# A change to a kernel

A Trainium2 kernel in raw Bass. Each change is traced through the code before it is run; then its result is given, and at the end why.

## The inputs

From the reference program:

~~~python
kernel_name = 'mk_gnn_resnorm_d4_gnn_r16_982e66'
~~~

The reference program's inputs, by name, type and shape:

~~~text
x: float32 [3125, 128]
src: int32 [103125]
dst: int32 [103125]
edge_type_3: int32 [103125]
L0_gnn_W: float32 [3, 128, 128]
L0_gnn_a_src: float32 [3, 128]
L0_gnn_a_dst: float32 [3, 128]
L0_gnn_b: float32 [3, 128]
L1_gnn_g_in: float32 [128]
L1_gnn_be_in: float32 [128]
L1_gnn_w1: float32 [128, 256]
L1_gnn_b1: float32 [256]
L1_gnn_g1: float32 [256]
L1_gnn_be1: float32 [256]
L1_gnn_w2: float32 [256, 128]
L1_gnn_b2: float32 [128]
L1_gnn_g2: float32 [128]
L1_gnn_be2: float32 [128]
L2_gnn_W: float32 [3, 128, 128]
L2_gnn_att_src: float32 [3, 4, 32]
L2_gnn_att_dst: float32 [3, 4, 32]
L2_gnn_bias: float32 [3, 128]
L2_gnn_rel_w: float32 [3]
L3_gnn_wq: float32 [128, 128]
L3_gnn_bq: float32 [128]
L3_gnn_wk: float32 [128, 128]
L3_gnn_bk: float32 [128]
L3_gnn_wv: float32 [128, 128]
L3_gnn_bv: float32 [128]
L3_gnn_wo: float32 [128, 128]
L3_gnn_bo: float32 [128]
L3_gnn_w1: float32 [128, 512]
L3_gnn_b1: float32 [512]
L3_gnn_w2: float32 [512, 128]
L3_gnn_b2: float32 [128]
L3_gnn_g1: float32 [128]
L3_gnn_be1: float32 [128]
L3_gnn_g2: float32 [128]
L3_gnn_be2: float32 [128]
~~~

## The kernel

This version passes the check below. Parts that the changes do not touch are left out, as marked.

~~~python
from contextlib import ExitStack
import concourse.bass as bass
from concourse import mybir
F32 = mybir.dt.float32
F16 = mybir.dt.float16
BF16 = mybir.dt.bfloat16
I32 = mybir.dt.int32
U32 = mybir.dt.uint32
ALU = mybir.AluOpType
ACT = mybir.ActivationFunctionType
AX = mybir.AxisListType
N = 3125
P = 125
NB = N // P
D = 128
PAD = 128
ROWS = 128
E = 103125
CH = P
NCH = E // CH
R = 3
DG = 5
# ... lines 23 to 25 left out
SUB = 25
# ... lines 27 to 29 left out
STAGES = 3
EPS = 1e-5
ROUND = 12582912.0
class Chain:
    def __init__(self, eng, sem, base=0):
        self.eng, self.sem, self.n, self.base = eng, sem, 0, base
    def __call__(self, ins):
        self.n += 1
        ins.then_inc(self.sem, 1)
        self.eng.wait_ge(self.sem, self.base + self.n)
# ... lines 40 to 43 left out
def ready_first(eng, *values):
    for value in values:
        eng.compute_val(value)
# ... lines 47 to 52 left out
        sb = lambda name, shape, dt: ctx.enter_context(nc.sbuf_tensor(name, shape, dt))
# ... lines 54 to 57 left out
        top = sb("subtop", [P, NCH // SUB], F32)
# ... lines 59 to 67 left out
        rows = sb("rows_of", [P, DG], U32)
# ... lines 69 to 257 left out
        sb = lambda name, shape, dt: ctx.enter_context(nc.sbuf_tensor(name, shape, dt))
# ... lines 259 to 427 left out
def batch_norm(nc, K, S, tag, z, out, g=None, b=None, relu=False, rows=None, bias=None):
    with ExitStack() as ctx:
        sb = lambda name, shape, dt: ctx.enter_context(nc.sbuf_tensor(tag + name, shape, dt))
        st = sb("st", [D, 7, 6], F32)
        mv = sb("mv", [D, 2], F32)
        sc = sb("sc", [D, 2], F32)
        own, rstd, turned, filled_v, filled_a = (S(tag + "_" + n) for n in
                                                 ("own", "rstd", "turned", "filledv", "filleda"))
        with nc.Block() as block:
            def bank(eng, m):
                eng.wait_ge(turned, min(4 * m + 4, NB))
                w = min(500, N - 500 * m)
                return z[:, 500 * m:500 * m + w], K.ps[:, m, 0:w]
# ... lines 441 to 484 left out
def rows_norm(nc, K, S, tag, x, cols=None, dst=None, store=None):
    PIECES = ((0, 12), (12, 20), (20, NB))
    by_act = lambda k: k < 16 or k == 24
    with ExitStack() as ctx:
        sb = lambda name, shape, dt: ctx.enter_context(nc.sbuf_tensor(tag + name, shape, dt))
        st = sb("st", [P, NB, 6], F32)
        mv = sb("mv", [P, NB, 2], F32)
        shift = sb("shift", [P, NB], F32)
        summed, own, known, rstd, scaled, by_a, by_v, turned, stored = (S(tag + "_" + n) for n in (
            "summed", "own", "known", "rstd", "scaled", "bya", "byv", "turned", "stored"))
# ... lines 495 to 497 left out
        with nc.Block() as block:
# ... lines 499 to 516 left out
            def _(v):
                link = Chain(v, own)
                def statistics(p):
                    k0, k1 = PIECES[p]
# ... lines 521 to 529 left out
                def scale(p):
                    k0, k1 = PIECES[p]
# ... lines 532 to 550 left out
            def _(act):
                for p, (k0, k1) in enumerate(PIECES):
                    act.wait_ge(known, p + 1)
                    act.activation(mv[:, k0:k1, 1], mv[:, k0:k1, 1], ACT.Sqrt).then_inc(rstd, 1)
                    act.wait_ge(scaled, p + 1)
                    for k in range(k0, k1):
                        if by_act(k):
                            act.activation(x[:, k], read(k), ACT.Identity, bias=shift[:, k:k + 1],
                                           scale=mv[:, k, 1:2]).then_inc(by_a, 1)
                if dst is not None:
                    for m in range(7):
                        if moved_by_act(m):
                            act.wait_ge(turned, min(4 * m + 4, NB))
                            act.activation(*column_move(m), ACT.Copy)
            if store is not None:
                @block.sync
                def _(sp):
                    rows = store.rearrange("(b p) f -> p b f", p=P)
                    for k0, k1 in PIECES:
                        sp.wait_ge(by_a, done_a(k1))
                        sp.wait_ge(by_v, k1 - done_a(k1))
                        for h in (slice(0, 112), slice(112, P)):
# ... lines 573 to 608 stand in the diff
    def exp_of_addends(self, act):
        act.wait_ge(self.tr, 2)
        act.activation(self.c[:], self.tm[:], ACT.Exp).then_inc(self.ur, 1)
    def high(self, act, q):
        s = slice(5 * q, 5 * q + 5)
        act.wait_ge(self.vals_ready, 4 * q + 4)
        act.activation(self.parts[:, s, :, 0], self.val[:, q % self.rooms].rearrange("p b h a f -> p b h (a f)"),
                       ACT.Copy).then_inc(self.part, 1)
    def factors(self, v, link):
        H, F, FH, hx, u, val, thr, gmax = self.H, self.F, D // self.H, self.hx, self.u, self.val, self.thr, self.gmax
        for q in range(5):
            v.wait_ge(self.projv, 5 * q + 5)
# ... lines 621 to 624 left out
        v.tensor_reduce(gmax[:, 0, 0:H], a_s.rearrange("p b h -> p h b"), AX.X, ALU.max).then_inc(self.mx, 1)
        v.tensor_reduce(gmax[:, 0, H:H + 1], self.piece[:], AX.X, ALU.max).then_inc(self.mx, 1)
        link(v.tensor_scalar(thr[:, 0], a_s, -1.0, None, ALU.mult))
        link(v.tensor_scalar(thr[:, 1], a_s, -STEEP, None, ALU.mult))
        v.wait_ge(self.mxr, 1)
        G = gmax[:, 1, 0:H].unsqueeze(1).to_broadcast([P, NB, H])
        v.tensor_tensor(self.asg[:], a_s, G, ALU.subtract).then_inc(self.asr, 1)
# ... lines 632 to 637 left out
        v.wait_ge(self.ur, 2)
        link(v.tensor_scalar(u[:, 2:4], u[:, 0:2], self.sv[:, 1:2], None, ALU.mult))
    def addends(self, v, link):
        H = self.H
        G = self.gmax[:, 1, 0:H].unsqueeze(1).to_broadcast([P, NB, H])
        link(v.tensor_tensor(self.t[:], self.hx[:, :, D + H:D + 2 * H], G, ALU.add))
        v.tensor_scalar(self.tm[:, :, :, 1], self.t[:], 0.8, 0.0, ALU.mult, ALU.min).then_inc(self.tr, 1)
        v.tensor_scalar(self.tm[:, :, :, 0], self.t[:], -0.8, 0.0, ALU.mult, ALU.min).then_inc(self.tr, 1)
    def values(self, v, q):
        H, FH, s = self.H, D // self.H, slice(5 * q, 5 * q + 5)
        h4 = self.hx[:, s, 0:D].rearrange("p b (h f) -> p b h f", h=H)
        ub = lambda i: self.u[:, i, s].unsqueeze(3).to_broadcast([P, 5, H, FH])
        val = self.val[:, q % self.rooms]
# ... lines 651 to 657 left out
    def low(self, v, q):
        s = slice(5 * q, 5 * q + 5)
        v.wait_ge(self.part, q + 1)
        v.tensor_tensor(self.parts[:, s, :, 1], self.val[:, q % self.rooms].rearrange("p b h a f -> p b h (a f)"),
                        self.parts[:, s, :, 0], ALU.subtract).then_inc(self.ready, 1)
@phase
def layer_one(nc, K, S, tag, k, counts, bias, degree=False, behind_stores=False):
    F, AHEAD = D + 2, 3
    VALUES_AFTER, LOW_AFTER = {1: 2, 5: 3, 10: 4}, {3: 1, 8: 2, 13: 3, 18: 4}
    HIGH_AFTER = {1: 1, 4: 2, 9: 3, 14: 4}
    TURNED_AT, FILLED_AT, STATS_AT, HALF = 8, 12, 16, 1700
    with ExitStack() as ctx:
        sb = lambda name, shape, dt: ctx.enter_context(nc.sbuf_tensor(tag + name, shape, dt))
        hx = sb("hx", [P, NB, D + 8], F32)
        Q = Scores(sb, lambda n: S(tag + "_" + n), 1, F, hx, 5)
        ad = sb("ad", [P, NB, P], F32)
        if behind_stores:
            room = K.stage[:].rearrange("p a r h d -> p (a r h d)")
            ct = room[:, 0:125 * PAD].rearrange("p (c b s d) -> p c b s d", c=5, b=5, s=5)
# ... lines 677 to 679 left out
            ct = sb("ct", [ROWS, 5, 5, 5, PAD], F16)
            sel = sb("sel", [P, 5, 2, 5, PAD], F16)
            tmp = sb("tmp", [P, 5, F], F32)
        num = sb("num", [P, 5, F], F32)
        rden = sb("rden", [P, 5], F32)
# ... lines 685 to 688 left out
        msk = sb("msk", [P, 5, 5, PAD], BF16)
        landed = [S(f"{tag}_landed{c}") for c in range(5)]
        (padded, mready, turns, below, masked, used, full, half, drained, root, divided, normed, turned, filled, rstd) = (
            S(tag + "_" + n) for n in ("padded", "mready", "turns", "below", "masked", "used", "full", "half", "drained",
                                       "root", "divided", "normed", "turned", "filled", "rstd"))
# ... lines 694 to 698 left out
        with nc.Block() as block:
# ... lines 700 to 718 left out
                def step(g, s):
                    act.wait_ge(below, 25 * g + s + 1)
                    act.sem_inc(turns, 1)
                    act.activation(msk[:, s % 5, :, 0:P], ad[:, bass.ds(5 * g, 5), 0:P], ACT.Relu,
                                   bias=Q.thr[:, 1, s, 0:1], scale=-STEEP).then_inc(mready, 1)
                def drain(g, b):
                    sums_complete(act, g, b)
                    act.wait_ge(drained, 5 * g + b + 1)
                    act.sem_inc(turns, 1)
                    act.activation(tmp[:, b], K.ps[0:P, b, 0:F], ACT.Copy,
                                   scale=Q.c[:, bass.ds(5 * g + b, 1), 0, 0]).then_inc(half, 1)
# ... lines 730 to 792 left out
                def step(g, s):
                    products(g, s)
                    rest(*((g, s - 1) if s else (g - 1, NB - 1)))
                def drain(g, b):
                    sums_complete(v, g, b)
                    v.wait_ge(half, 5 * g + b + 1)
                    if degree:
                        v.tensor_copy(K.dinv[:, bass.ds(5 * g + b, 1)], K.ps[0:P, b, F - 1:F])
                        v.tensor_copy(K.dinv2[:, bass.ds(5 * g + b, 1)], K.ps[0:P, b, 2 * F - 1:2 * F])
                    v.scalar_tensor_tensor(num[:, b], K.ps[0:P, b, F:2 * F], Q.c[:, bass.ds(5 * g + b, 1), 0, 1],
                                           tmp[:, b], ALU.mult, ALU.add).then_inc(drained, 1)
                def divide(g):
                    v.wait_ge(drained, 5 * g + 10)
                    v.reciprocal(rden[:], num[:, :, D]).then_inc(divided, 1)
                    v.wait_ge(divided, 2 * g + 1)
                    v.tensor_scalar(rden[:], rden[:], Q.top[:], None, ALU.mult).then_inc(divided, 1)
                    v.wait_ge(divided, 2 * g + 2)
                    v.wait_ge(turned, g + 1)
                    v.tensor_tensor(z[:], num[:, :, 0:D], rden[:].unsqueeze(2).to_broadcast([P, 5, D]), ALU.mult
                                    ).then_inc(normed, 1)
# ... lines 813 to 869 left out
            def _(pe):
                Q.project(pe, K, k)
                for m in range(7):
                    w = min(500, N - 500 * m)
                    pe.wait_ge(Q.projv, (NB - 1 - m) // 7 * 7 + m + 1)
                    pe.matmul(K.ps[0:P, m, 0:w], K.wext[:, k, D + 1:D + 2].to_broadcast([D, P]),
                              K.zT[:, 500 * m:500 * m + w], start=True, stop=True).then_inc(Q.adp, 1)
                pe.sem_inc(used, 25)
                pe.sem_inc(turned, 1)
# ... lines 879 to 884 left out
                def turn(g, first):
                    for s in range(NB):
                        if s == TURNED_AT and not first:
                            turn_back(g - 1)
                        if s % 5 == 0:
                            pe.wait_ge(landed[s // 5], 16 * g + 16)
                            if first:
                                pe.wait_ge(Q.ready, s // 5 + 1)
                        pe.wait_ge(masked, 25 * g + s + 1)
                        for b in range(5):
                            if s == 0:
                                if first:
                                    pe.wait_ge(Q.adt, b + 1)
                                pe.wait_ge(drained, 5 * g + b + 1)
                                pe.matmul(K.ps[:, b, 0:2 * F], K.zeros[0:P, 0:128], K.zeros[0:P, 0:2 * F], start=True,
                                          stop=True)
                            for a in range(2):
                                for p in range(2):
                                    ins = pe.matmul(K.ps[:, b, a * F:(a + 1) * F], sel[:, s % 5, a, b],
                                                    Q.mv[:, s, (2 * p + a) * F:(2 * p + a + 1) * F],
                                                    start=False, stop=False, skip_group_check=True)
                            if s == NB - 1 and b < 4:
                                ins.then_inc(full, 1)
                        ins.then_inc(used, 1)
                turn(0, True)
                with pe.Fori(1, 5) as g:
# ... lines 911 to 928 stand in the diff
        spread = K.ps[0:P].rearrange("p (h k) f -> p h (k f)", h=H)[:, :, 0:5 * PAD].rearrange("p h (b d) -> p h b d", d=PAD)
        ROUNDS = [(5 + 4 * m, 5 + m % 3) for m in range(5)]
# ... lines 931 to 1136 stand in the diff
        self.piece = sb(tag + "piece", [P, 5], F32)
        self.m = sb(tag + "m", [P, 2], F32)
        self.factor = sb(tag + "factor", [P, 1], F32)
        self.own, self.greatest, self.known, self.scaling, self.part, self.ready = (S(tag + "_" + n) for n in (
            "own", "greatest", "known", "scaling", "part", "ready"))
    def greatest_of(self, v, q):
        return v.tensor_reduce(self.piece[:, q:q + 1], self.val[:, 5 * q:5 * q + 5], AX.XY, ALU.max,
                               apply_absolute_value=True)
    def factors(self, v, link):
        m, factor = self.m, self.factor
        v.tensor_reduce(m[:, 0:1], self.piece[:], AX.X, ALU.max).then_inc(self.greatest, 1)
        v.wait_ge(self.known, 1)
        link(v.tensor_scalar(m[:, 1:2], m[:, 1:2], TINY, None, ALU.max))
        link(v.reciprocal(factor[:], m[:, 1:2]))
        v.tensor_scalar(factor[:], factor[:], TOP, None, ALU.mult).then_inc(self.scaling, 1)
        v.tensor_scalar(self.span, m[:, 1:2], 1.0 / TOP, None, ALU.mult).then_inc(self.scaling, 1)
    def over_partitions(self, pool):
        pool.wait_ge(self.greatest, 1)
        pool.partition_all_reduce(self.m[:, 1:2], self.m[:, 0:1], P, bass.bass_isa.ReduceOp.max).then_inc(self.known, 1)
    def high(self, act, q):
        s = slice(5 * q, 5 * q + 5)
        act.wait_ge(self.scaling, 1)
        act.activation(self.parts[:, s, 0, 0:D], self.val[:, s], ACT.Copy, scale=self.factor[:]).then_inc(self.part, 1)
    def low(self, v, q):
        s = slice(5 * q, 5 * q + 5)
        v.wait_ge(self.scaling, 2)
        v.wait_ge(self.part, q + 1)
        v.scalar_tensor_tensor(self.parts[:, s, 1, 0:D], self.val[:, s], self.factor[:], self.parts[:, s, 0, 0:D],
                               ALU.mult, ALU.subtract).then_inc(self.ready, 1)
@phase
def gather_rows(nc, K, S, tag, ct, parts, span, rows, terms=None):
    made, taken, used, full, drained = (S(tag + "_" + n) for n in ("made", "taken", "used", "full", "drained"))
    landed = [S(f"{tag}_landed{c}") for c in range(5)]
    with ExitStack() as ctx:
        sb = lambda name, shape, dt: ctx.enter_context(nc.sbuf_tensor(name, shape, dt))
        Q = Split(sb, S, tag, rows, parts, span)
        with nc.Block() as block:
# ... lines 1174 to 1189 left out
            def _(pe):
# ... lines 1191 to 1203 left out
                def turn(g, first):
# ... lines 1205 to 1259 left out
    W = D + 1
    H, DH = 8, 16
# ... lines 1262 to 1265 left out
        sb = lambda name, shape, dt: ctx.enter_context(nc.sbuf_tensor(tag + name, shape, dt))
# ... lines 1267 to 1272 left out
        (turned, moved, used, drained, cleared, own, mult, red, centred, exped, turns) = (S(tag + "_" + n) for n in (
            "turned", "moved", "used", "drained", "cleared", "own", "mult", "red", "centred", "exped", "turns"))
        made, taken, unit = (S(tag + "_" + n) for n in ("made", "taken", "unit"))
        landed = [S(f"{tag}_landed{g}") for g in range(5)]
        Q = Split(sb, S, tag + "q", qkv[:, :, D:2 * D], parts, span)
# ... lines 1278 to 1456 left out
STEEP = 1.0e8
# ... lines 1458 to 1466 left out
ROW_QKV = 3 * D + 3
NROW = ROW_QKV + 3 * D
class Names:
    pass
def build(nc, args, out):
    K = Names()
    K.src_in, K.dst_in, K.typ_in = (args[n] for n in ("src", "dst", "typ"))
    K.x_in, K.w_in, K.cols_in, K.rows_in = (args[n] for n in ("x_in", "w_in", "cols_in", "rows_in"))
    K.w1_in, K.w2_in, K.wq_in, K.wk_in = (args[n] for n in ("w1_in", "w2_in", "wq_in", "wk_in"))
    K.wv_in, K.wo_in, K.fw1_in, K.fw2_in = (args[n] for n in ("wv_in", "wo_in", "fw1_in", "fw2_in"))
    with ExitStack() as ctx:
        sb = lambda name, shape, dt: ctx.enter_context(nc.sbuf_tensor(name, shape, dt))
        S = lambda name: ctx.enter_context(nc.semaphore(name))
        col = lambda name, i=0: K.cols[:, COL[name] + i:COL[name] + i + 1]
        K.ps = ctx.enter_context(nc.psum_tensor("ps", [128, 8, 512], F32))
        K.counts = nc.dram_tensor("counts", [R, ROWS, NB, NB, PAD], F16)
        K.counts_all = nc.dram_tensor("counts_all", [ROWS, NB, NB, PAD], F16)
        K.edge_keys = nc.dram_tensor("edge_keys", [2 * E], F32)
        K.ad_rows = nc.dram_tensor("ad_rows", [4, NB, PAD], F32)
        K.x = sb("x", [P, NB, D], F32)
        K.zT = sb("zT", [D, N], F32)
        K.wext = sb("wext", [D, 6, D + 8], F32)
        K.cols = sb("cols", [D, NCOL], F32)
        K.rows = sb("rows", [128, NROW], F32)
        K.relw = sb("relw", [128, 6], F32)
        K.w1 = sb("w1", [D, 2, D], F32)
        K.w2 = sb("w2", [D, 2, D], F32)
        K.wqkv = sb("wqkv", [D, 3 * D], F32)
        K.wo = sb("wo", [D, D], F32)
        K.fw1 = sb("fw1", [D, 4, D], F32)
        K.fw2 = sb("fw2", [D, 4, D], F32)
        K.ident = sb("ident", [128, 128], F32)
        K.ident16 = sb("ident16", [128, 128], F16)
        K.zeros = sb("zeros", [ROWS, 512], BF16)
        K.dinv = sb("dinv", [P, NB], F32)
        K.dinv2 = sb("dinv2", [P, NB], F32)
        K.stored = S("stored")
        c0 = ctx.enter_context(ExitStack())
        K.stage = c0.enter_context(nc.sbuf_tensor("stage", [ROWS, STAGES, R, NB, PAD], F16))
        K.total = c0.enter_context(nc.sbuf_tensor("total", [ROWS, 2, NB, PAD], F16))
        with nc.cleanup_on_exit():
            with ExitStack() as c2:
                sb2 = lambda name, shape, dt: c2.enter_context(nc.sbuf_tensor(name, shape, dt))
# ... lines 1510 to 1525 left out
        with nc.cleanup_on_exit(), ExitStack() as c2:
            sb2 = lambda name, shape, dt: c2.enter_context(nc.sbuf_tensor(name, shape, dt))
            z = sb2("z1", [P, NB, D], F32)
            parts = sb2("parts1", [P, NB, 2, D], F16)
            span = sb2("span1", [P, 1], F32)
            ct = sb2("ct1", [ROWS, 5, 5, 5, PAD], F16)
            wide = sb2("wide1", [D, 2, N], F32)
            w1, w2 = K.w1, K.w2
            batch_norm(nc, K, "b1", K.zT, K.zT, col("g_in"), col("be_in"))
            gather_rows(nc, K, "c1", ct, parts, span[:], z[:])
            turn_to_columns(nc, K, "t2", z, K.zT)
            linear_columns(nc, K, "l1", [(wide[:, j], [(w1[:, j], K.zT)], col("b1", j), None, None) for j in range(2)])
            for j in range(2):
                batch_norm(nc, K, f"b2{j}", wide[:, j], wide[:, j], col("g1", j), col("be1", j), relu=True)
# ... lines 1540 to 1549 stand in the diff
            att = sb2("att3", [P, NB, D], F32)
            with ExitStack() as c3:
                sb3 = lambda name, shape, dt: c3.enter_context(nc.sbuf_tensor(name, shape, dt))
                qkv = sb3("qkv", [P, NB, 3 * D], F32)
                parts = sb3("parts3", [P, NB, 2, D + 1], F16)
                span = sb3("span3", [P, 1], F32)
                ct = sb3("ct3", [ROWS, 5, 5, 5, PAD], F16)
                attend_to_keys(nc, K, "c3", ct, parts, span[:], qkv, att)
            with ExitStack() as c3:
                sb3 = lambda name, shape, dt: c3.enter_context(nc.sbuf_tensor(name, shape, dt))
                wo, fw1, fw2 = K.wo, K.fw1, K.fw2
                aT = sb3("aT", [D, N], F32)
# ... lines 1562 to 1602 left out
~~~

## The check

Each version is built for the chip and then run in the instruction-level simulator with its race detector on. The run must end, and the outputs must be finite and agree with the reference within bounds. A version can fail by a data race, a semaphore race, a deadlock, NaN or inf, wrong values, a read of memory that it has not written, or a refusal by the build. The simulator fills memory that was never written with NaN and refuses most reads of bytes that still belong to an earlier tile. The race detector takes semaphore waits and drains, with what follows from them, as order. Queue order serves between TensorE's matmuls and transposes, except in the row-tile case below; on another engine it does not order a compute instruction's write after an earlier compute instruction's read, whatever the distance. It also counts as data races, when nothing orders them, two engines on one PSUM bank and 32-partition quadrant, reads included; two matmuls from different row tiles of one tiling mode into one bank and quadrant; and two Pool instructions in which different Q7 cores both read or both write the same 16 partitions, the cores being counted from each operand's start partition. A wait on an engine's compute instruction covers its earlier compute instructions. Most reads of SBUF or PSUM bytes last written under another tensor's name are refused, padding included.

## Change 1, to the kernel above

~~~diff
--- before.py
+++ after.py
@@ -573,36 +573,41 @@
                             sp.dma_start(rows[h, k0:k1], x[h, k0:k1]).then_inc(stored, 16)
                     sp.wait_ge(stored, 32 * len(PIECES))
 class Scores:
-    def __init__(self, sb, S, H, F, hx, rooms):
+    def __init__(self, sb, S, H, F, hx, rooms, like=None):
         self.H, self.F, self.W, self.sign, self.hx = H, F, D + 2 * H, 1.0 if H == 1 else -1.0, hx
         self.rooms = rooms
-        self.val = sb("val", [P, rooms, 5, H, 2, F], F32)
-        self.gmax = sb("gmax", [P, 2, H + 1], F32)
-        self.piece = sb("piece", [P, 5], F32)
-        self.asg = sb("asg", [P, NB, H], F32)
-        self.u = sb("u", [P, 4, NB, H], F32)
-        self.t = sb("t", [P, NB, H], F32)
-        self.tm = sb("tm", [P, NB, H, 2], F32)
-        self.sv = sb("sv", [P, 2], F32)
-        self.mv = sb("mv", [P, NB, (4 if H == 1 else 6) * H * F], F16)
-        self.top = sb("top", [P, 1], F32)
-        self.thr = sb("thr", [P, 2, NB, H], F32)
-        self.c = sb("c", [P, NB, H, 2], F32)
+        if like is None:
+            self.val = sb("val", [P, rooms, 5, H, 2, F], F32)
+            self.gmax = sb("gmax", [P, 2, H + 1], F32)
+            self.piece = sb("piece", [P, 5], F32)
+            self.asg = sb("asg", [P, NB, H], F32)
+            self.u = sb("u", [P, 4, NB, H], F32)
+            self.t = sb("t", [P, NB, H], F32)
+            self.tm = sb("tm", [P, NB, H, 2], F32)
+            self.sv = sb("sv", [P, 2], F32)
+            self.mv = sb("mv", [P, NB, (4 if H == 1 else 6) * H * F], F16)
+            self.top = sb("top", [P, 1], F32)
+            self.thr = sb("thr", [P, 2, NB, H], F32)
+            self.c = self.tm
+        else:
+            self.val, self.gmax, self.piece, self.asg, self.u, self.t = like.val, like.gmax, like.piece, like.asg, like.u, like.t
+            self.tm, self.sv, self.mv, self.top, self.thr, self.c = like.tm, like.sv, like.mv, like.top, like.thr, like.c
         self.parts = self.mv[:, :, 0:4 * H * F].rearrange("p b (h c f) -> p b h c f", h=H, c=2)
         (self.proj, self.projv, self.adp, self.adt, self.own, self.mx, self.mxr, self.asr, self.ur, self.tr,
          self.vals_ready, self.part, self.ready) = (
             S(n) for n in ("proj", "projv", "adp", "adt", "own", "mx", "mxr", "asr", "ur", "tr",
                                        "vals", "part", "ready"))
-    def project(self, pe, K, k):
+    def project(self, pe, K, k, bank=lambda b: b % 7, banks=7, room=lambda b: None):
         for b in range(NB):
-            if b >= 7:
-                pe.wait_ge(self.projv, b - 6)
-            pe.matmul(K.ps[0:P, b % 7, 0:self.W], K.zT[:, P * b:P * b + P], K.wext[:, k, 0:self.W],
+            if b >= banks:
+                pe.wait_ge(self.projv, b - banks + 1)
+            room(b)
+            pe.matmul(K.ps[0:P, bank(b), 0:self.W], K.zT[:, P * b:P * b + P], K.wext[:, k, 0:self.W],
                       start=True, stop=True).then_inc(self.proj, 1)
-    def move_and_exp(self, act, K):
+    def move_and_exp(self, act, K, bank=lambda b: b % 7):
         for b in range(NB):
             act.wait_ge(self.proj, b + 1)
-            act.activation(self.hx[:, b, 0:self.W], K.ps[0:P, b % 7, 0:self.W], ACT.Copy).then_inc(self.projv, 1)
+            act.activation(self.hx[:, b, 0:self.W], K.ps[0:P, bank(b), 0:self.W], ACT.Copy).then_inc(self.projv, 1)
         act.wait_ge(self.asr, 1)
         act.activation(self.u[:, 0], self.asg[:], ACT.Exp).then_inc(self.ur, 1)
         act.activation(self.u[:, 1], self.asg[:], ACT.Exp, scale=0.2).then_inc(self.ur, 1)
@@ -911,18 +916,20 @@
                     turn(g, False)
                 turn_back(4)
 @phase
-def layer_heads(nc, K, S, tag, k, counts, r):
+def layer_heads(nc, K, S, k0):
     H, F, AHEAD = 4, 33, 3
     HF = H * F
     VALUES_AFTER, LOW_AFTER = {3: 2, 8: 3, 13: 4}, {2: 1, 6: 2, 11: 3, 16: 4}
     HIGH_AFTER = {4: 2, 9: 3, 14: 4}
+    BEHIND = (0, 1, 2, 3)
+    BANK = lambda b: (b + 5) % 8
+    SPREAD_AFTER = (21, 23, 25, 25)
     by_act = lambda s: list(range(2 if s % 8 == 7 else 1, H))
     masks = [sum(len(by_act(i)) for i in range(s)) for s in range(NB + 1)]
     with ExitStack() as ctx:
-        sb = lambda name, shape, dt: ctx.enter_context(nc.sbuf_tensor(tag + name, shape, dt))
+        sb = lambda name, shape, dt: ctx.enter_context(nc.sbuf_tensor("rel" + name, shape, dt))
         hx = sb("hx", [P, NB, D + 8], F32)
-        num = hx[:].rearrange("p b f -> p (b f)")[:, 0:NB * HF].rearrange("p (b h f) -> p b h f", b=NB, h=H)
-        Q = Scores(sb, lambda n: S(tag + "_" + n), H, F, hx, 2)
+        num = sb("num", [P, 5, H, F], F32)
         ct = sb("ct", [ROWS, 5, 5, 5, PAD], F16)
         ad = sb("ad", [P, 2, H, 5 * PAD], F32)
         sel = sb("sel", [P, 5, H, 5, PAD], F16)
@@ -931,206 +938,263 @@
         adr = ad[0:H, 1].rearrange("p h d -> p (h d)")[:, 0:20 * PAD].rearrange("p (b d) -> p b d", d=PAD)
         msk = sb("msk", [P, 5, 3, 5, PAD], BF16)
         tmp = sb("tmp", [P, 2, 2 * HF], F32)
-        rden = sb("rden", [P, NB, 4], F32)
-        landed = [S(f"{tag}_landed{c}") for c in range(5)]
-        (padded, adst, ad_landed, masked, used, full, scaled, drained, mready, turns) = (
-            S(tag + "_" + n) for n in ("padded", "adst", "ad_landed", "masked", "used", "full", "scaled", "drained",
-                                       "mready", "turns"))
+        rden = sb("rden", [P, 5, H], F32)
+        x4 = K.x[:].rearrange("p b (h f) -> p b h f", h=4)
+        padded, biased = S("rel_padded"), S("rel_biased")
+        rel, Q = [], None
+        for r in range(R):
+            w = Names()
+            Q = w.Q = Scores(sb, lambda n: S(f"r{r}_{n}"), H, F, hx, 2, like=Q)
+            w.landed = [S(f"r{r}_landed{c}") for c in range(5)]
+            (w.adst, w.ad_landed, w.masked, w.used, w.full, w.scaled, w.drained, w.mready, w.turns, w.divided, w.added) = (
+                S(f"r{r}_" + n) for n in ("adst", "ad_landed", "masked", "used", "full", "scaled", "drained", "mready",
+                                          "turns", "divided", "added"))
+            rel.append(w)
         with nc.Block() as block:
             @block.gpsimd
             def _(pool):
                 pool.memset(adr[:, :, P:PAD], 0.0).then_inc(padded, 1)
                 pool.memset(sel[:, :, 0:2, :, P:PAD], 0.0).then_inc(padded, 1)
                 pool.memset(msk[:, :, :, :, P:PAD], 0.0).then_inc(padded, 1)
-                pool.wait_ge(Q.mx, 2)
-                pool.partition_all_reduce(Q.gmax[:, 1], Q.gmax[:, 0], P, bass.bass_isa.ReduceOp.max).then_inc(Q.mxr, 1)
+                for r, w in enumerate(rel):
+                    pool.wait_ge(w.Q.mx, 2)
+                    pool.partition_all_reduce(w.Q.gmax[:, 1], w.Q.gmax[:, 0], P, bass.bass_isa.ReduceOp.max).then_inc(w.Q.mxr, 1)
+                    if r == 0:
+                        pool.wait_ge(biased, 1)
+                        pool.tensor_tensor(K.x[:], K.x[:], K.rows[0:P, 0:D].unsqueeze(1).to_broadcast([P, NB, D]), ALU.add
+                                           ).then_inc(biased, 1)
             @block.sync
             def _(sp):
-                for c in range(5):
-                    sp.dma_start(ct[:, c], counts[:, 0:5, 5 * c:5 * c + 5]).then_inc(landed[c], 16)
-                sp.wait_ge(padded, 1)
-                sp.wait_ge(Q.adt, 9)
-                sp.dma_start(K.ad_rows[0:H, 5:NB], adr).then_inc(adst, 16)
-                sp.wait_ge(adst, 16)
-                with sp.Fori(1, 5) as g:
-                    slot, first = sp.snap(g % 2), sp.snap(5 * g)
-                    made, had = sp.snap(25 * g + 1), sp.snap(16 * g)
-                    ready_first(sp, slot, first, made, had)
-                    sp.wait_ge(used, made)
-                    sp.wait_ge(ad_landed, had)
-                    sp.dma_start(ad[:, bass.ds(slot, 1)].rearrange("p a h d -> p (a h) d"),
-                                 K.ad_rows[0:H, bass.ds(first, 5)].rearrange("h b d -> h (b d)").partition_broadcast(P)
-                                 ).then_inc(ad_landed, 16)
+                for r, w in enumerate(rel):
+                    used, landed, counts = w.used, w.landed, K.counts[r]
                     for c in range(5):
-                        sp.wait_ge(used, 25 * g + 5 * c + 5)
-                        sp.dma_start(ct[:, c], counts[:, bass.ds(first, 5), 5 * c:5 * c + 5]).then_inc(landed[c], 16)
+                        if r > 0:
+                            sp.wait_ge(rel[r - 1].used, 125 + 5 * c + 5)
+                        sp.dma_start(ct[:, c], counts[:, 0:5, 5 * c:5 * c + 5]).then_inc(landed[c], 16)
+                    if r == 0:
+                        sp.wait_ge(padded, 1)
+                    else:
+                        sp.wait_ge(rel[r - 1].ad_landed, 80)
+                    sp.wait_ge(w.Q.adt, 9)
+                    sp.dma_start(K.ad_rows[0:H, 5:NB], adr).then_inc(w.adst, 16)
+                    sp.wait_ge(w.adst, 16)
+                    with sp.Fori(1, 5) as g:
+                        slot, first = sp.snap(g % 2), sp.snap(5 * g)
+                        made, had = sp.snap(25 * g + 1), sp.snap(16 * g)
+                        ready_first(sp, slot, first, made, had)
+                        sp.wait_ge(used, made)
+                        sp.wait_ge(w.ad_landed, had)
+                        sp.dma_start(ad[:, bass.ds(slot, 1)].rearrange("p a h d -> p (a h) d"),
+                                     K.ad_rows[0:H, bass.ds(first, 5)].rearrange("h b d -> h (b d)").partition_broadcast(P)
+                                     ).then_inc(w.ad_landed, 16)
+                        for c in range(5):
+                            sp.wait_ge(used, 25 * g + 5 * c + 5)
+                            sp.dma_start(ct[:, c], counts[:, bass.ds(first, 5), 5 * c:5 * c + 5]).then_inc(landed[c], 16)
             @block.scalar
             def _(act):
-                act.sem_inc(ad_landed, 16)
-                def step(g, s):
-                    act.wait_ge(masked, 25 * g + s + 1)
-                    act.sem_inc(turns, 1)
-                    for n, h in enumerate(by_act(s)):
-                        act.activation(msk[:, s % 5, n, :, 0:P], ad[:, bass.ds(g % 2, 1), h]
-                                       .rearrange("p a (b d) -> p (a b) d", d=PAD)[:, :, 0:P],
-                                       ACT.Relu, bias=Q.thr[:, 1, s, h:h + 1],
-                                       scale=-STEEP).then_inc(mready, 1)
-                Q.move_and_exp(act, K)
-                for h in range(H):
-                    act.wait_ge(Q.adp, h + 1)
-                    act.activation(ad[:, 0, h].rearrange("p (b d) -> p b d", d=PAD)[:, :, 0:P], spread[:, h, :, 0:P],
-                                   ACT.Copy).then_inc(Q.adt, 1)
-                Q.high(act, 0)
-                Q.exp_of_addends(act)
-                Q.high(act, 1)
-                act.wait_ge(Q.adt, 4)
-                for s in range(NB):
-                    step(0, s)
-                    if s in HIGH_AFTER:
-                        Q.high(act, HIGH_AFTER[s])
-                    if s < 5:
-                        b0, bank = ROUNDS[s]
-                        act.wait_ge(Q.adp, 5 + s)
-                        act.activation(adr[:, b0 - 5:b0 - 1, 0:P], K.ps[0:H, bank, 0:500].rearrange("p (b c) -> p b c", c=P),
+                def relation(r):
+                    w, Q = rel[r], rel[r].Q
+                    act.sem_inc(w.ad_landed, 16)
+                    def step(g, s):
+                        act.wait_ge(w.masked, 25 * g + s + 1)
+                        act.sem_inc(w.turns, 1)
+                        for n, h in enumerate(by_act(s)):
+                            act.activation(msk[:, s % 5, n, :, 0:P], ad[:, bass.ds(g % 2, 1), h]
+                                           .rearrange("p a (b d) -> p (a b) d", d=PAD)[:, :, 0:P],
+                                           ACT.Relu, bias=Q.thr[:, 1, s, h:h + 1],
+                                           scale=-STEEP).then_inc(w.mready, 1)
+                    Q.move_and_exp(act, K, BANK)
+                    if r > 0:
+                        act.wait_ge(rel[r - 1].masked, 130)
+                    for h in range(H):
+                        act.wait_ge(Q.adp, h + 1)
+                        act.activation(ad[:, 0, h].rearrange("p (b d) -> p b d", d=PAD)[:, :, 0:P], spread[:, h, :, 0:P],
                                        ACT.Copy).then_inc(Q.adt, 1)
-                with act.Fori(1, 5) as g:
-                    act.wait_ge(ad_landed, 16 * g + 16)
+                    Q.high(act, 0)
+                    Q.exp_of_addends(act)
+                    Q.high(act, 1)
+                    if r == 0:
+                        act.wait_ge(padded, 1)
+                    act.wait_ge(Q.adt, 4)
                     for s in range(NB):
-                        step(g, s)
+                        step(0, s)
+                        if s in HIGH_AFTER:
+                            Q.high(act, HIGH_AFTER[s])
+                        if s < 5:
+                            b0, bank = ROUNDS[s]
+                            act.wait_ge(Q.adp, 5 + s)
+                            act.activation(adr[:, b0 - 5:b0 - 1, 0:P], K.ps[0:H, bank, 0:500]
+                                           .rearrange("p (b c) -> p b c", c=P), ACT.Copy).then_inc(Q.adt, 1)
+                    with act.Fori(1, 5) as g:
+                        act.wait_ge(w.ad_landed, 16 * g + 16)
+                        for s in range(NB):
+                            step(g, s)
+                for r in range(R):
+                    relation(r)
             @block.vector
             def _(v):
-                link = Chain(v, Q.own)
-                v.sem_inc(drained, 5)
-                v.sem_inc(masked, 5)
-                wr = K.relw[0:P, 3 + r:4 + r]
-                def step(g, s):
-                    n, c = len(by_act(s)), ct[0:P, s // 5, :, s % 5]
-                    v.wait_ge(ad_landed, 16 * g + 16)
-                    v.wait_ge(landed[s // 5], 16 * g + 16)
-                    v.wait_ge(used, 25 * g + s + 21)
-                    for h in range(H - n):
-                        v.scalar_tensor_tensor(
-                            sel[:, s % 5, h, :, 0:P],
-                            ad[:, bass.ds(g % 2, 1), h].rearrange("p a (b d) -> p (a b) d", d=PAD)[:, :, 0:P],
-                            Q.thr[:, 0, s, h:h + 1], c[:, :, 0:P], ALU.is_lt, ALU.mult)
-                    v.wait_ge(mready, masks[NB] * g + masks[s + 1])
-                    v.tensor_tensor(sel[:, s % 5, H - n:H], msk[:, s % 5, 0:n],
-                                    c.unsqueeze(1).to_broadcast([P, n, 5, PAD]), ALU.min).then_inc(masked, 1)
-                def low(q):
-                    s = slice(5 * q, 5 * q + 5)
-                    Q.low(v, q)
-                    for p in range(2):
-                        if p == 1:
-                            v.wait_ge(Q.ready, 3 * q + 1)
-                        v.tensor_scalar(Q.mv[:, s, (4 + p) * HF:(5 + p) * HF].rearrange("p b (h f) -> p b h f", h=H),
-                                        Q.parts[:, s, :, p].rearrange("p b h (a f) -> p b h a f", a=2)[:, :, :, 1],
-                                        -1.0, None, ALU.mult).then_inc(Q.ready, 1)
-                def drain(g):
-                    for b in range(6):
-                        if b < 4:
-                            v.wait_ge(full, 4 * g + b + 1)
-                        elif b == 4:
-                            v.wait_ge(used, 25 * g + 50)
-                        if b < 5:
-                            v.tensor_tensor(tmp[:, b % 2].rearrange("p (x f) -> p x f", f=F),
-                                            K.ps[0:P, b, 0:2 * HF].rearrange("p (x f) -> p x f", f=F),
-                                            Q.c[:, bass.ds(5 * g + b, 1)].rearrange("p b h a -> p (b h a)").unsqueeze(2)
-                                            .to_broadcast([P, 2 * H, F]), ALU.mult).then_inc(drained, 1)
-                        if b > 0:
-                            v.wait_ge(drained, 5 * g + b + 5)
-                            t4 = tmp[:, (b - 1) % 2].rearrange("p (h a f) -> p h a f", h=H, a=2)
-                            v.tensor_tensor(num[:, bass.ds(5 * g + b - 1, 1)].rearrange("p b h f -> p (b h) f"),
-                                            t4[:, :, 0], t4[:, :, 1], ALU.add).then_inc(scaled, 1)
-                            v.wait_ge(scaled, 5 * g + b)
-                if r == 0:
-                    bias = K.rows[0:P, 0:D]
-                    link(v.tensor_scalar(bias, bias, wr, None, ALU.mult))
-                    for i in range(1, R):
-                        link(v.scalar_tensor_tensor(bias, K.rows[0:P, i * D:(i + 1) * D], K.relw[0:P, 3 + i:4 + i], bias,
-                                                    ALU.mult, ALU.add))
-                    link(v.tensor_tensor(K.x[:], K.x[:], bias.unsqueeze(1).to_broadcast([P, NB, D]), ALU.add))
-                Q.factors(v, link)
-                Q.values(v, 0)
-                Q.addends(v, link)
-                Q.values(v, 1)
-                low(0)
-                v.wait_ge(padded, 3)
-                v.wait_ge(Q.adt, 4)
-                for s in range(NB):
-                    step(0, s)
-                    if s in VALUES_AFTER:
-                        Q.values(v, VALUES_AFTER[s])
-                    if s in LOW_AFTER:
-                        low(LOW_AFTER[s])
-                for s in range(AHEAD):
-                    step(1, s)
-                v.wait_ge(Q.ur, 3)
-                drain(0)
-                with v.Fori(1, 4) as g:
+                def relation(r):
+                    w, Q = rel[r], rel[r].Q
+                    link = Chain(v, Q.own)
+                    v.sem_inc(w.drained, 5)
+                    v.sem_inc(w.masked, 5)
+                    wr = K.relw[0:P, 3 + r:4 + r]
+                    def step(g, s):
+                        n, c = len(by_act(s)), ct[0:P, s // 5, :, s % 5]
+                        v.wait_ge(w.ad_landed, 16 * g + 16)
+                        v.wait_ge(w.landed[s // 5], 16 * g + 16)
+                        v.wait_ge(w.used, 25 * g + s + 21)
+                        for h in range(H - n):
+                            v.scalar_tensor_tensor(
+                                sel[:, s % 5, h, :, 0:P],
+                                ad[:, bass.ds(g % 2, 1), h].rearrange("p a (b d) -> p (a b) d", d=PAD)[:, :, 0:P],
+                                Q.thr[:, 0, s, h:h + 1], c[:, :, 0:P], ALU.is_lt, ALU.mult)
+                        v.wait_ge(w.mready, masks[NB] * g + masks[s + 1])
+                        v.tensor_tensor(sel[:, s % 5, H - n:H], msk[:, s % 5, 0:n],
+                                        c.unsqueeze(1).to_broadcast([P, n, 5, PAD]), ALU.min).then_inc(w.masked, 1)
+                    def low(q):
+                        s = slice(5 * q, 5 * q + 5)
+                        Q.low(v, q)
+                        for p in range(2):
+                            if p == 1:
+                                v.wait_ge(Q.ready, 3 * q + 1)
+                            v.tensor_scalar(Q.mv[:, s, (4 + p) * HF:(5 + p) * HF].rearrange("p b (h f) -> p b h f", h=H),
+                                            Q.parts[:, s, :, p].rearrange("p b h (a f) -> p b h a f", a=2)[:, :, :, 1],
+                                            -1.0, None, ALU.mult).then_inc(Q.ready, 1)
+                    def drain(g):
+                        for b in range(6):
+                            if b < 4:
+                                v.wait_ge(w.full, 4 * g + b + 1)
+                            elif b == 4:
+                                v.wait_ge(w.used, 25 * g + 50)
+                            if b < 5:
+                                v.tensor_tensor(tmp[:, b % 2].rearrange("p (x f) -> p x f", f=F),
+                                                K.ps[0:P, b, 0:2 * HF].rearrange("p (x f) -> p x f", f=F),
+                                                Q.c[:, bass.ds(5 * g + b, 1)].rearrange("p b h a -> p (b h a)").unsqueeze(2)
+                                                .to_broadcast([P, 2 * H, F]), ALU.mult).then_inc(w.drained, 1)
+                            if b > 0:
+                                v.wait_ge(w.drained, 5 * g + b + 5)
+                                t4 = tmp[:, (b - 1) % 2].rearrange("p (h a f) -> p h a f", h=H, a=2)
+                                v.tensor_tensor(num[:, b - 1], t4[:, :, 0], t4[:, :, 1], ALU.add).then_inc(w.scaled, 1)
+                    def divisors(g):
+                        v.wait_ge(w.scaled, 5 * g + 5)
+                        v.reciprocal(rden[:], num[:, :, :, 32]).then_inc(w.divided, 1)
+                    def weights(g):
+                        v.wait_ge(w.divided, 3 * g + 1)
+                        v.tensor_scalar(rden[:], rden[:], wr, Q.top[:], ALU.mult, ALU.mult).then_inc(w.divided, 1)
+                    def divide(g):
+                        v.wait_ge(w.divided, 3 * g + 2)
+                        v.tensor_tensor(num[:, :, :, 0:32], num[:, :, :, 0:32],
+                                        rden[:].unsqueeze(3).to_broadcast([P, 5, H, 32]), ALU.mult).then_inc(w.divided, 1)
+                    def add(g):
+                        v.wait_ge(w.divided, 3 * g + 3)
+                        own = x4[:, bass.ds(5 * g, 5)]
+                        v.tensor_tensor(own, own, num[:, :, :, 0:32], ALU.add).then_inc(w.added, 1)
+                    if r == 0:
+                        bias = K.rows[0:P, 0:D]
+                        link(v.tensor_scalar(bias, bias, wr, None, ALU.mult))
+                        link(v.scalar_tensor_tensor(bias, K.rows[0:P, D:2 * D], K.relw[0:P, 4:5], bias, ALU.mult, ALU.add))
+                        v.scalar_tensor_tensor(bias, K.rows[0:P, 2 * D:3 * D], K.relw[0:P, 5:6], bias, ALU.mult, ALU.add
+                                               ).then_inc(biased, 1)
+                    Q.factors(v, link)
+                    Q.values(v, 0)
+                    Q.addends(v, link)
+                    Q.values(v, 1)
+                    low(0)
+                    if r == 0:
+                        v.wait_ge(padded, 3)
+                    v.wait_ge(Q.adt, 4)
+                    for s in range(NB):
+                        step(0, s)
+                        if s in VALUES_AFTER:
+                            Q.values(v, VALUES_AFTER[s])
+                        if s in LOW_AFTER:
+                            low(LOW_AFTER[s])
+                    for s in range(AHEAD):
+                        step(1, s)
+                    v.wait_ge(Q.ur, 3)
+                    drain(0)
+                    if r == 0:
+                        v.wait_ge(biased, 2)
+                    with v.Fori(1, 4) as g:
+                        for s in range(AHEAD, NB):
+                            step(g, s)
+                            if s - AHEAD in BEHIND:
+                                (divisors, weights, divide, add)[BEHIND.index(s - AHEAD)](g - 1)
+                        for s in range(AHEAD):
+                            step(g + 1, s)
+                        v.wait_ge(w.added, g)
+                        drain(g)
                     for s in range(AHEAD, NB):
-                        step(g, s)
-                    for s in range(AHEAD):
-                        step(g + 1, s)
-                    drain(g)
-                for s in range(AHEAD, NB):
-                    step(4, s)
-                drain(4)
-                v.wait_ge(scaled, 25)
-                link(v.reciprocal(rden[:], num[:, :, :, 32]))
-                link(v.tensor_scalar(rden[:], rden[:], wr, Q.top[:], ALU.mult, ALU.mult))
-                link(v.tensor_tensor(num[:, :, :, 0:32], num[:, :, :, 0:32],
-                                     rden[:].unsqueeze(3).to_broadcast([P, NB, 4, 32]), ALU.mult))
-                x4 = K.x[:].rearrange("p b (h f) -> p b h f", h=4)
-                v.tensor_tensor(x4, x4, num[:, :, :, 0:32], ALU.add)
+                        step(4, s)
+                        if s - AHEAD in BEHIND:
+                            (divisors, weights, divide, add)[BEHIND.index(s - AHEAD)](3)
+                    v.wait_ge(w.added, 4)
+                    drain(4)
+                    divisors(4)
+                    weights(4)
+                    divide(4)
+                    add(4)
+                    if r < R - 1:
+                        v.wait_ge(w.added, 5)
+                for r in range(R):
+                    relation(r)
             @block.tensor
             def _(pe):
-                Q.project(pe, K, k)
-                for h in range(H):
-                    pe.wait_ge(Q.projv, min(23 + 2 * h, NB))
-                    wide = K.wext[:, k, D + H + h:D + H + h + 1].to_broadcast([D, P])
-                    pe.matmul(spread[:, h, 0:4, 0:P], wide, K.zT[:, 0:4 * P], start=True, stop=True)
-                    pe.matmul(spread[:, h, 4, 0:P], wide, K.zT[:, 4 * P:5 * P], start=True, stop=True).then_inc(Q.adp, 1)
-                def addend_rows(m):
-                    b0, bank = ROUNDS[m]
-                    pe.wait_ge(Q.adt, 4 if m < 3 else m + 2)
-                    pe.matmul(K.ps[0:H, bank, 0:500], K.wext[:, k, D + H:D + 2 * H], K.zT[:, P * b0:P * b0 + 500],
-                              start=True, stop=True).then_inc(Q.adp, 1)
-                for m in range(3):
-                    addend_rows(m)
-                pe.sem_inc(used, 25)
-                def turn(g, first):
-                    for s in range(NB):
-                        if s % 5 == 0:
-                            pe.wait_ge(landed[s // 5], 16 * g + 16)
-                            if first:
-                                pe.wait_ge(Q.ready, 3 * (s // 5) + 3)
-                        pe.wait_ge(masked, 25 * g + s + 6)
-                        vs = Q.mv[:, s]
-                        for b in range(5):
-                            if s == 0:
+                def relation(r):
+                    w, Q, k = rel[r], rel[r].Q, k0 + r
+                    def room(b):
+                        if r > 0 and 3 <= b < 8:
+                            pe.wait_ge(rel[r - 1].drained, 26 + b - 3)
+                    Q.project(pe, K, k, BANK, 8, room)
+                    for h in range(H):
+                        pe.wait_ge(Q.projv, SPREAD_AFTER[h])
+                        wide = K.wext[:, k, D + H + h:D + H + h + 1].to_broadcast([D, P])
+                        pe.matmul(spread[:, h, 0:4, 0:P], wide, K.zT[:, 0:4 * P], start=True, stop=True)
+                        pe.matmul(spread[:, h, 4, 0:P], wide, K.zT[:, 4 * P:5 * P], start=True, stop=True).then_inc(Q.adp, 1)
+                    def addend_rows(m):
+                        b0, bank = ROUNDS[m]
+                        pe.wait_ge(Q.adt, 4 if m < 3 else m + 2)
+                        pe.matmul(K.ps[0:H, bank, 0:500], K.wext[:, k, D + H:D + 2 * H], K.zT[:, P * b0:P * b0 + 500],
+                                  start=True, stop=True).then_inc(Q.adp, 1)
+                    for m in range(3):
+                        addend_rows(m)
+                    pe.sem_inc(w.used, 25)
+                    def turn(g, first):
+                        for s in range(NB):
+                            if s % 5 == 0:
+                                pe.wait_ge(w.landed[s // 5], 16 * g + 16)
                                 if first:
-                                    pe.wait_ge(Q.adt, 4)
-                                pe.wait_ge(drained, 5 * g + b + 1)
-                                pe.matmul(K.ps[:, b, 0:2 * HF], K.zeros[0:P, 0:128], K.zeros[0:P, 0:2 * HF], start=True,
-                                          stop=True)
-                            for h in range(H):
+                                    pe.wait_ge(Q.ready, 3 * (s // 5) + 3)
+                            pe.wait_ge(w.masked, 25 * g + s + 6)
+                            vs = Q.mv[:, s]
+                            for b in range(5):
+                                if s == 0:
+                                    if first:
+                                        pe.wait_ge(Q.adt, 4)
+                                    pe.wait_ge(w.drained, 5 * g + b + 1)
+                                    pe.matmul(K.ps[:, b, 0:2 * HF], K.zeros[0:P, 0:128], K.zeros[0:P, 0:2 * HF], start=True,
+                                              stop=True)
+                                for h in range(H):
+                                    for p in range(2):
+                                        pe.matmul(K.ps[:, b, 2 * h * F:2 * (h + 1) * F], sel[:, s % 5, h, b],
+                                                  vs[:, (h * 2 + p) * 2 * F:(h * 2 + p + 1) * 2 * F],
+                                                  start=False, stop=False, skip_group_check=True)
                                 for p in range(2):
-                                    pe.matmul(K.ps[:, b, 2 * h * F:2 * (h + 1) * F], sel[:, s % 5, h, b],
-                                              vs[:, (h * 2 + p) * 2 * F:(h * 2 + p + 1) * 2 * F],
-                                              start=False, stop=False, skip_group_check=True)
-                            for p in range(2):
-                                ins = pe.matmul(K.ps[:, b, 0:2 * HF].rearrange("p (h a f) -> p h a f", h=H, a=2)[:, :, 1],
-                                                ct[0:P, s // 5, b, s % 5],
-                                                vs[:, (4 + p) * HF:(5 + p) * HF].rearrange("p (h f) -> p h f", h=H),
-                                                start=False, stop=False, skip_group_check=True)
-                            if s == NB - 1 and b < 4:
-                                ins.then_inc(full, 1)
-                        ins.then_inc(used, 1)
-                        if first and s < 2:
-                            addend_rows(s + 3)
-                turn(0, True)
-                with pe.Fori(1, 5) as g:
-                    turn(g, False)
+                                    ins = pe.matmul(K.ps[:, b, 0:2 * HF].rearrange("p (h a f) -> p h a f", h=H, a=2)[:, :, 1],
+                                                    ct[0:P, s // 5, b, s % 5],
+                                                    vs[:, (4 + p) * HF:(5 + p) * HF].rearrange("p (h f) -> p h f", h=H),
+                                                    start=False, stop=False, skip_group_check=True)
+                                if s == NB - 1 and b < 4:
+                                    ins.then_inc(w.full, 1)
+                            ins.then_inc(w.used, 1)
+                            if first and s < 2:
+                                addend_rows(s + 3)
+                    turn(0, True)
+                    with pe.Fori(1, 5) as g:
+                        turn(g, False)
+                for r in range(R):
+                    relation(r)
 class Split:
     def __init__(self, sb, S, tag, val, parts, span):
         self.val, self.parts, self.span = val, parts, span
@@ -1540,10 +1604,8 @@
             gather_rows(nc, K, "c2", ct, parts, span[:], z[:], [(wide[:, j], w2[:, j]) for j in range(2)])
             batch_norm(nc, K, "b3", K.zT, K.zT, col("g2"), col("be2"), relu=True, rows=z, bias=col("b2"))
             rows_norm(nc, K, "ln1", K.x, cols=K.zT, dst=K.zT)
-        for r in range(R):
-            tag = f"r{r}"
-            with nc.cleanup_on_exit():
-                layer_heads(nc, K, tag, 3 + r, K.counts[r], r)
+        with nc.cleanup_on_exit():
+            layer_heads(nc, K, 3)
         rows_norm(nc, K, "ln2", K.x, dst=K.zT)
         with ExitStack() as c2:
             sb2 = lambda name, shape, dt: c2.enter_context(nc.sbuf_tensor(name, shape, dt))
~~~

### Trace

1. The diff, hunk by hunk.
 - `Scores.__init__`: adds `like`, so later relations share the first one's tensors; `self.c = self.tm` replaces a separate tensor `c`.
 - `project` / `move_and_exp`: bank, bank count and a `room(b)` callback become parameters; the defaults keep 7 banks.
 - `layer_heads`: three relations in one block, each with its own semaphores; `BANK = (b + 5) % 8`, `SPREAD_AFTER`; `num` becomes its own `[P, 5, H, F]`, `rden` `[P, 5, H]`.
 - Pool: loop of three reductions, plus the bias add on `K.x` with `biased`.
 - SP: `ct` loads of r+1 wait on `rel[r - 1].used`, `K.ad_rows` store on `ad_landed` 80.
 - Act: waits `rel[r - 1].masked` 130 before rewriting `ad`, and `padded` 1.
 - Vector: `drain` loses `v.wait_ge(scaled, 5 * g + b)`; `divisors`, `weights`, `divide`, `add` run per turn.
 - PE: relation loop with `room`. The caller makes one call under one cleanup.

2. `self.c = self.tm`. Act runs `act.activation(self.c[:], self.tm[:], ACT.Exp)` in place, after `tr` 2. Could v rewrite `tm` for r+1 while `c` is still read? The readers are v's drain multiplies. v passes `v.wait_ge(w.added, 5)` before r+1, and that wait covers its earlier instructions. Act's exp of r is behind `Q.ur` 3. Closed.

3. Projection banks. b=0,1,2 use banks 5,6,7; b=3..7 use 0..4; b=8 uses 5 again. For b=8 the wait is `projv` 1, meaning b=0 was read; for b=24 it is 17, meaning b=16 (also bank 5) was read. For r>0, b=3 waits on old `drained` 26 and b=7 on 30. `drained` starts at 5, and drain(4) bank b takes it to 26+b, so bank 0 needs 26 and bank 4 needs 30. Banks 5 to 7 were last read by act in rounds 2, 3 and 4; act's later `mready`, v's `masked` and PE's wait on it order those reads.

4. Spread. Head h uses banks 2h and 2h+1. Bank 0 last holds b=19 and bank 1 b=20, so 21; banks 2, 3 hold 21, 22, so 23; bank 4 holds 23 and bank 5 holds 24, so 25. `SPREAD_AFTER` matches. Rows into banks 5 to 7 wait for `adt` 4, and m=3 waits for 5. No bank conflict here.

5. `ct` across relations. `used` is 25 plus one per step; chunk c of turn 4 ends at 25+100+5c+5 = 130+5c. The wait is `125 + 5 * c + 5`, equal. v's reads of `ct` precede `masked`, which PE waits for. Closed.

6. `ad`. Act rewrites slot 0 after old `masked` 130 = 5+125, and v's last `masked` follows its wait on all `mready`, so act's own reads are covered too. `adr` lies in slot 1; its padding in r+1 comes from the DMA of g=3, whose source rows in `K.ad_rows` hold the zero padding at the same offsets (125 to 127 of each 128). `K.ad_rows` is rewritten after `ad_landed` 80 = 16+4*16. Closed by `sp.wait_ge(rel[r - 1].ad_landed, 80)`.

7. Shared tensors at a relation change. `mv` is written by act in r+1 after `vals_ready`, which v raises after `added` 5. That follows drain(4), which waited for `used` 25*4+50 = 150, PE's last. `hx` is overwritten by act after `proj`; v's reads of it precede `masked` increments PE already waited for. `gmax[:, 1]` is rewritten by Pool after the new `mx`, past v's waits. `sel` is also behind `used` 150.

8. Pool bias add. v raises `biased` to 1 after its last bias instruction; Pool waits 1, adds into `K.x`, and raises it to 2; v waits 2 before the first `add`. All operands are SBUF and start at partition 0, so GpSimd may take them and core counting agrees. Closed.

9. Space, since growth takes the sum near the limit. Per partition, persistent without `cols`: 12800+12500+3264+3084+24+1024+1024+1536+512+2048+2048+512+256+1024+200 = 41856. Phase: `hx` 13600; Scores 10560+40+20+400+1600+400+800+8+39600+4+800 = 54232; `num` 2640, `ct` 32000, `ad` 20480, `sel` 25600, `msk` 19200, `tmp` 2112, `rden` 80; together 169944. The total is 211800 bytes plus `cols` and rounding, against about 212992 by the Trainium skill's SBUF page (224 KiB less 16 KiB scratch). Rounding to 32 bytes would add about 260, leaving about 930 for `cols`. `NCOL` is left out, but a few dozen columns fit. The semaphores are 3*(13+5+11)+2 = 89 in this phase, below the 256 on the core, of which some are reserved.

10. Vector drain, by hand, g=0. `drained` starts at 5.
 b=0: wait `full` 1; multiply M0 writes `tmp[:, 0]`, `drained` to 6.
 b=1: wait `full` 2; M1 writes `tmp[:, 1]`, `drained` to 7; wait `drained` 0+1+5 = 6, so M0 is done; add A0 reads `tmp[:, 0]`, writes `num[:, 0]`, raises `scaled` to 1.
 b=2: wait `full` 3; M2 writes `tmp[:, 2 % 2]`, which is `tmp[:, 0]`.
 Does anything order A0's read before M2's write? Before the change `v.wait_ge(scaled, 5 * g + b)` stood at the end of b=1 and waited for exactly A0. It is gone. The wait on `drained` 6 precedes A0 and covers only M0. `full` 3 is raised by PE's last matmul on bank 2, which waits for nothing from A0. The next v wait, `drained` 7, comes after M2.

11. Could queue order serve? By the stated check, on an engine other than TensorE queue order does not order a compute instruction's write after an earlier compute instruction's read. The Vector page of the Trainium skill likewise calls the DRAIN a start-to-start gap and not a visibility fence. The same pair recurs: A1 reads `tmp[:, 1]` and M3 writes it at b=3, then A2 and M4. In a middle turn, g=2, M2 waits for `full` 11 and again nothing on `scaled`. The race stays open in every drain.

12. The other vector reuse. `divisors(g)` waits for `scaled` 5g+5, all five adds. `weights`, `divide` and `add` wait for `divided` 3g+1, 3g+2, 3g+3. `num` is rewritten by drain(g) only after `added` g, and `rden` by divisors(g) after the same wait. `divisors` comes too late for `tmp`, since it stands after the whole drain. In turn 4, `added` 4 precedes drain(4) and `added` 5 closes the relation.

13. Progress. Act's order of `high(0)`, exp, `high(1)` matches v's values 0, addends, values 1. PE's `room` waits are met by drain(4) of the old relation, which needs nothing from the new one. No cycle appears.

14. Weighing. Relation changes, banks, counts and the shared `c` all close. The fault certain on every schedule is the unguarded reuse of `tmp[:, b % 2]` in `drain`, first met in relation 0, turn 0, at b=2. The only smaller doubt is the space margin with `NCOL` unseen. The forecast is a data race on `tmp` between the Vector engine's add and its multiply two banks later.

Verdict before the run: it fails with a data race (chance of passing: 6 in 100).

### Result

The version failed with a data race.

~~~text
RaceCondition: Single-core race (core 0)
WRITE(reltmp) without proper synchronization with prior op READ(reltmp) which is DVE instruction #3039, but this WRITE is only synchronized with DVE instructions through #3037.
Prior Instruction I-17104 : DVE TensorTensor wait:S[r0_drained]>=6 out=[dt.float32@relnum_set:[[660, 125], [1, 132]]] in=[dt.float32@reltmp_set:[[528, 125], [66, 4], [1, 33]], dt.float32@reltmp_set+33:[[528, 125], [66, 4], [1, 33]]] op=AluOpType.add  update:S[r0_scaled]++1
Current Instruction I-17106 : DVE TensorTensor wait:S[r0_full]>=3 out=[dt.float32@reltmp_set:[[528, 125], [1, 264]]] in=[dt.float32@ps_set+1024:[[4096, 125], [1, 264]], dt.float32@reltm_set+16:[[200, 125], [1, 8], [0, 33]]] op=AluOpType.mult  update:S[r0_drained]++1
~~~

## Trying a fix

Step 10 of the trace already found this fault. In the message, I-17104, DVE #3039, is A0 with `drained` 6; I-17106 is M2 with `full` 3, synchronised only through #3037. Before each multiply from b=2 on, the repair must supply `scaled` at 5g+b-1.

~~~diff
--- before.py
+++ after.py
@@ -1068,4 +1068,6 @@
                             elif b == 4:
                                 v.wait_ge(w.used, 25 * g + 50)
+                            if 1 < b < 5:
+                                v.wait_ge(w.scaled, 5 * g + b - 1)
                             if b < 5:
                                 v.tensor_tensor(tmp[:, b % 2].rearrange("p (x f) -> p x f", f=F),
~~~

At b=2, 3 and 4 exactly b-1 adds of the turn are issued, so counts 5g+1 to 5g+3 are reachable and cover the reader of the same `tmp` half. The next drain follows `divisors`, which waited for `scaled` 5g+5. No tensor or semaphore is added. The remaining risk is a second fault at a relation change or in left-out lines; steps 3 to 8 and 12 recount cleanly, so a pass is likely. Chance of passing: 85 in 100.

The patched version passed the check.

The patched version passed the check, as forecast; it was not run on a chip. The three waits cure the fault with no excess order: at b=2, 3 and 4, `scaled` 5g+b-1 counts exactly the add that read the slot about to be written. They give up only the overlap of that add with the multiply, and leave out two of the kernel's old five waits per drain, those at the end of b=4 and b=5, for `scaled` 5g+4 and 5g+5. The code shows no other place to mend.

## Why change 1 failed

The deciding rule comes from the stated check: off TensorE, queue order does not order a compute instruction's write after an earlier compute instruction's read. Before the change, `v.wait_ge(scaled, 5 * g + b)` after each add protected the reuse of `tmp[:, b % 2]`.

Whether a chip would be harmed is unclear. The Trainium skill's Vector engine page measures stale same-engine reads after writes and says that the DRAIN is no visibility fence, but that does not settle a write after a read.

The trace in hindsight. The forecast was right, and step 10 decided it; step 11 gave the rule. Step 9 rests on left-out lines: `NCOL` is not printed, and the sum of 211800 bytes leaves out `K.stage` and `K.total`, whose release is not printed either. The patched version keeps the same buffers, banks, relation changes and every wait of the failing version, and adds only the waits in `drain`, so its pass settles for the build and simulator the doubts on space, on the shared `c`, on banks and on progress in steps 2 to 9 and 13.

To carry over. When a completion wait is moved out of a loop into a later helper, list every buffer it protected: a two-slot scratch tile reused inside the loop needs a wait or drain that covers its earlier reader before each rewrite, even on one Vector queue under this check.
